# A change to a kernel

A Trainium2 kernel in raw Bass. Each change is traced through the code before it is run; then its result is given, and at the end why.

## The inputs

From the reference program:

~~~python
kernel_name = 'mk_gnn_preln_d2_gnn_r8_3ab9ff'
~~~

The reference program's inputs, by name, type and shape:

~~~text
x: float32 [12500, 64]
src: int32 [400000]
dst: int32 [400000]
edge_attr_64: float32 [400000, 64]
edge_weight: float32 [400000]
L0_gnn_W: float32 [64, 64]
L0_gnn_b: float32 [64]
L1_gnn_global_attr: float32 [512, 64]
L1_gnn_W1: float32 [192, 64]
L1_gnn_b1: float32 [64]
L1_gnn_W2: float32 [64, 64]
L1_gnn_b2: float32 [64]
L1_gnn_W3: float32 [64, 64]
L1_gnn_b3: float32 [64]
L1_gnn_g1: float32 [64]
L1_gnn_bt1: float32 [64]
L1_gnn_g2: float32 [64]
L1_gnn_bt2: float32 [64]
L1_gnn_g3: float32 [64]
L1_gnn_bt3: float32 [64]
~~~

## The kernel

This version passes the check below. Parts that the changes do not touch are left out, as marked.

~~~python
import concourse.bass as bass
from concourse import mybir
from contextlib import ExitStack
N = 12500
E = 400000
D = 64
P = 128
B = -(-N // P)
LAST = N - (B - 1) * P
NPAD = B * P
W = D + 1
T = 25
TT = E // P
CS = TT // T
ST = 5
KS = T // ST
KB = ST * B
UB = 5
HU = 7
HV = 16
HT = 15
HP = -(-(TT + T) // HT) * HT
HG = 42 * HT
HS = -(-HP // HG)
HR = HU * HT
HC = HV * HT
TG = 13
CA = 77
EG = CA * P * TG
TA = 18
NT = (E - EG) // P
NB = NT // TA
SPAN = 7
KEY = SPAN * B
KH = KEY // 2
RA = TA * SPAN
BI = 5
NI = CS // UB - 2
XB = 2
TB = BI * TA
RB = max(CA, NB)
UNIT = 1024
UT = UNIT // P
NU = -(-E // UNIT)
NL = 35
LR = 7
PPC = 7
NP = 2 * NL * PPC + LR
PR = 7
ON_ACT = (1, 3, 5, 8, 10, 12)
LEAD = 3
AHEAD = PPC - 5
CW = -(-TG // 3)
BY_ACT = [n % (2 * PPC) in ON_ACT for n in range(2 * PPC + LEAD)]
MADE = [BY_ACT[0:n + 1].count(BY_ACT[n]) for n in range(2 * PPC + LEAD)]
A_BANK = [(0, 1, 2, 5, 7)[n % 5] for n in range(30)] + [0, 1, 2, 5, 0, 1]
A_PREV = [max([m for m in range(n) if A_BANK[m] == A_BANK[n]], default=None) for n in range(2 * TA)]
LAST_7 = max(n for n in range(2 * TA) if A_BANK[n] == 7)
P_BANK = [(2, 3, 5, 6, 7)[j % 5] for j in range(2 * PPC)]
P_BACK = [min(d for d in range(1, 2 * PPC + 1) if P_BANK[(j - d) % (2 * PPC)] == P_BANK[j]) for j in range(2 * PPC)]
NG = 7
GB = B // NG
GC = GB * D
GP = GB // 2
COLS = B // 2 * P
BAD = P - LAST
H0 = 4 * P
H1 = GC - H0
OUTSIDE = 16384.0
EPS = 1e-5
assert HU * HV >= B and HT % ST == 0
assert CS * T == TT and TT * P == E and EG + NB * TA * P == E and RA <= P and NB == BI * NI + 1 + XB and TB <= P and TA % 3 == 0
assert UB * (NI + 2) == CS and UB == BI and NP - LR + 2 >= NU + B - 1 and 2 * NL + 6 < CA
assert 2 * PPC % LR == 0 and 2 * PPC % PR == 0 and not BY_ACT[0] and CA % 2 == 1
def gnn_kernel(nc, x, src, dst, ea, ew, w0, b0, gattr, w1, b1, w2, b2, w3, b3, g1, bt1, g2, bt2, g3, bt3, out):
    f32, bf16, f16, i32 = mybir.dt.float32, mybir.dt.bfloat16, mybir.dt.float16, mybir.dt.int32
    ALU, ACT, AX = mybir.AluOpType, mybir.ActivationFunctionType, mybir.AxisListType
# ... lines 78 to 85 left out
    h_tab = nc.dram_tensor("h_tab", [NPAD, D], f32).ap()
    sorted_d = nc.dram_tensor("sorted_d", [NU * UNIT, W], f32).ap()
    units_v = sorted_d.rearrange("(r j) d -> r (j d)", j=UT)
    base_d = nc.dram_tensor("base_d", [RB, 2], f32).ap()
    basei_d = nc.dram_tensor("basei_d", [RB, 2], i32).ap()
    cnt_d = nc.dram_tensor("cnt_d", [1, NPAD], f32).ap()
    rec_d = nc.dram_tensor("rec_d", [1, NPAD], f32).ap()
    ctx = ExitStack()
    with ctx:
        def sb(name, shape, dt=f32):
            return ctx.enter_context(nc.sbuf_tensor(name, shape, dt))
        def sem(name):
            return ctx.enter_context(nc.semaphore(name))
        VT = sb("VT", [P, (B + 1) * P])
        AT = sb("AT", [P, (B + 1) * P])
        Hs = sb("Hs", [P, B * D])
        S1 = sb("S1", [P, HP // 2 + 1 + UB * T * W])
        A = VT[:, 0:B * RA]
        A_out = A.rearrange("p (h r) -> p h r", r=RA)
        X1 = Hs
        X2 = Hs
        DB = (HU + HV) * HG // 2
        dst_all = AT[0:CA, DB:DB + P * TG].bitcast(i32)
        dst_rest = AT[0:NB, DB + P * TG:DB + P * TG + P * TA].bitcast(i32)
        EB = HP // 2 + 1
# ... lines 111 to 115 left out
        LB = 2 * TG * D + TG * P
        ld = S1[:, LB:LB + LR * UT * W].rearrange("p (q t w) -> p q t w", q=LR, t=UT)
        PB = LB + LR * UT * W
# ... lines 119 to 122 left out
        cmask = AT[0:HR, 12230:12230 + HC]
        hots_u = [a[:, 0:HU * HG // 2].bitcast(bf16).rearrange("p (g k t) -> p g k t", k=HU, t=HT) for a in (VT, AT)]
        hots_v = [a[:, HU * HG // 2:DB].bitcast(bf16).rearrange("p (g k t) -> p g k t", k=HV, t=HT) for a in (VT, AT)]
        v_i = AT[:, DB:DB + TT].bitcast(i32)
        hi_i = VT[:, DB:DB + TT].bitcast(i32)
        v_b = VT[:, DB + TT:DB + TT + HP // 2 + 1].bitcast(bf16)[:, 0:HP]
        zrow = VT[0:NU * P - E // UT, 12100:12100 + UT * W]
        orow = VT[0:1, 11000:11000 + (B + 1) * ST]
        c1 = VT[0:B, 0:NP]
        c2 = VT[0:B, 1000:1000 + NP]
        Rl = AT[:, 0:COLS]
        sq_s = AT[:, COLS:2 * COLS]
        o_rows = VT[:, 0:NG * GC].rearrange("p (q n) -> p q n", q=NG)
        def pair_bufs(a):
            v = a.rearrange("p (k q n) -> p k q n", k=4, q=2)
            return v[:, 0], v[:, 1], v[:, 2], v[:, 3]
        hg1, xc1, sq1, hT1 = pair_bufs(VT[:, 3200:3200 + 8 * GC])
        hg2, xc2, sq2, hT2 = pair_bufs(S1[:, 0:8 * GC])
        csum = sb("csum", [HR, HV * ST])
        sel_u = sb("sel_u", [HR, HU])
# ... lines 143 to 151 left out
        O = sb("O", [P, KS, KB], f16)
# ... lines 153 to 168 left out
        ident = sb("ident", [P, P])
        fold = sb("fold", [P, P])
        before = sb("before", [P, P])
# ... lines 172 to 229 left out
        ct_i = S1[:, EB + 3300:EB + 3300 + HC].bitcast(i32)
        cmul = VT[0:HR, DB + 1000:DB + 1000 + HC]
        Wd = sb("Wd", [P, 5, P])
        Wo = sb("Wo", [D, P])
        w1c = sb("w1c", [D, P])
# ... lines 235 to 237 left out
        Ws = sb("Ws", [P, P])
        ln_s = sb("ln_s", [P, GB])
        ln_m = sb("ln_m", [P, GB])
        ln_v = sb("ln_v", [P, 2, GB])
        ln_r = sb("ln_r", [P, 2, GB])
        ln_q = sb("ln_q", [P, GB])
        eps_t = sb("eps_t", [P, 1])
        st = sb("st", [P, 16])
        bias = sb("bias", [P, 3])
        sums = sb("sums", [P, 16])
        PS = ctx.enter_context(nc.psum_tensor("PS", [P, 8 * 512], f32))
        def bank(n, width, parts_n=P):
            return PS[0:parts_n, n * 512:n * 512 + width]
        A_ps = [bank(n, KH) for n in A_BANK]
        rank_ps = [bank(4, KB), bank(7, KB)]
        MT_ps = [PS[n * D:(n + 1) * D, 5 * 512:5 * 512 + RA] for n in range(2)]
        MT_all = bank(5, RA)
        small_ps = PS[:, 3 * 512 + 448:3 * 512 + 464]
        M_ps = PS[0:RA, 3 * 512 + 128:3 * 512 + 192]
        aT_ps = bank(6, 5 * TB).rearrange("p (n t) -> p n t", t=TB)
        ab_ps = PS[0:RA, 6 * 512 + 5 * TB:6 * 512 + 5 * TB + BI]
        aw_ps = bank(3, P, D)
        iota_ps = bank(4, P)
        cnt_ps = bank(5, HC, HR)
        cntT_ps = bank(6, HU, HV * ST)
        ex_ps = bank(7, HV * ST, HU)
        tot_ps = PS[0:HU, 7 * 512 + 100:7 * 512 + 101]
        rb_ps = PS[0:HU, 7 * 512 + 102:7 * 512 + 103]
        row_ps = bank(4, (B + 1) * ST, 2)
        st_ps = PS[0:B, 6 * 512 + 20:6 * 512 + 22]
        cum_ps = PS[0:B, 6 * 512 + 16:6 * 512 + 17]
        beta_ps = bank(5, NP)
        dup_ps = bank(7, NP)
        win_ps = [bank(n, P) for n in (0, 1)]
        pair_ps = [bank(n, P, W) for n in P_BANK]
        f_ps = bank(7, P, D)
        T_ps = [PS[:, j * P:(j + 1) * P] for j in range(GP)]
        T_all = PS[:, 0:GC]
        V_ps = [PS[:, 1024 + j * P:1024 + (j + 1) * P] for j in range(GP)]
        V_all = PS[:, 1024:1024 + GC]
        Z_ps = [[bank(4, H0), bank(5, H1)], [bank(6, H0), bank(7, H1)]]
        E_ps = [[bank(5, H0), bank(6, H1)], [bank(2, H0), bank(3, H1)]]
        Y_ps = [PS[:, 0:GC], PS[:, 1024:1024 + GC]]
        s_in = sem("x_loaded")
        s_src = sem("src_loaded")
        s_w = sem("weights_loaded")
        s_da = sem("dst_loaded")
        s_zero = sem("zeros_ready")
        s_iota = sem("iotas_ready")
        s_const = sem("constants_ready")
        s_hi = sem("buckets_ready")
        s_hb = sem("buckets_narrowed")
        s_vb = sem("low_buckets_narrowed")
        s_hot = sem("digit_one_hots_ready")
        s_hp = sem("digit_one_hots_counted")
        s_cs2 = sem("streams_summed")
        s_ct = sem("digit_counts_product")
        s_ctT = sem("digit_counts_ready")
        s_ex = sem("row_prefixes_product")
        s_tu = sem("row_totals_ready")
# ... lines 298 to 364 left out
        s_ep = sem("edge_part_product")
        s_em = sem("edge_part_ready")
        s_na = sem("node_sums_added")
        s_a1 = sem("first_layer_activated")
        s_fok = sem("extra_buffers_free")
        s_fl = sem("extra_edges_loaded")
# ... lines 371 to 386 left out
        s_bp = sem("next_bias_product")
        s_wr = sem("next_weights_ready")
        s_b1 = sem("first_bias_ready")
        s_y = sem("normed_ready")
        s_yT = sem("normed_transposed")
        s_o = sem("out_rows_ready")
        s_out = [sem("out_stored_even"), sem("out_stored_odd")]
        cuts = [2 + (2 * UB - 2) * i // NG for i in range(NG + 1)]
        block = ctx.enter_context(nc.Block())
        @block.sync
        def _(sp):
            def load_rows(c, q):
                sp.dma_start(src_c[:, q, :], src_v[:, ds(c * T, T)]).then_inc(s_es[q], 16)
                sp.dma_start(es[:, q, :, 0:D],
                             ea_v[:, ds(c * T * D, T * D)].rearrange("p (t d) -> p t d", d=D)).then_inc(s_es[q], 16)
            def load_x(to):
                sp.dma_start(to[:, 0:(B - 1) * D].rearrange("p (b d) -> p b d", d=D),
                             x[0:(B - 1) * P, :].rearrange("(b p) d -> p b d", p=P)).then_inc(s_in, 16)
                sp.dma_start(to[0:LAST, (B - 1) * D:B * D], x[(B - 1) * P:N, :]).then_inc(s_in, 16)
            def load_batches(g, b, nb):
                sp.wait_ge(s_ak, g)
                for n in range(3):
                    a = tile_v[n][ds(b * TA, nb * TA), :]
                    sp.dma_start(arow_i[0:nb * TA, n, :], a.bitcast(i32) if n == 2 else a).then_inc(s_al, 16)
            def load_chunk(c, q):
                for to, a in zip((gsrc_i, gdst_i, gew), chunk_of):
                    sp.dma_start(to[:, q, 0:TG], a[ds(c * P, P), :]).then_inc(s_gm[q], 16)
            def refill(c, q, rounds):
                sp.wait_ge(s_sc[q], 16 * T * rounds)
                load_rows(c, q)
            sp.dma_start(src_i, src_v).then_inc(s_src, 16)
            sp.wait_ge(s_zero, 1)
            sp.dma_start(units_v[E // UT:NU * P, :], zrow).then_inc(s_da, 16)
            load_x(X1)
            for n, w in enumerate((w0, w1[0:D, :], w1[D:2 * D, :], w2, w3)):
                for o in (0, D):
                    sp.dma_start(Wd[o:o + D, n, o:o + D], w).then_inc(s_w, 16)
            sp.dma_start(Wo[:, D:P], w1[D:2 * D, :]).then_inc(s_w, 16)
            with nc.allow_non_contiguous_dma(reason="columns of 64 values"):
                for n, v in enumerate((b1, b2, b3, g1, g2, g3, bt1, bt2, bt3)):
                    for o in (0, D):
                        sp.dma_start(vecs[o:o + D, n:n + 1], v.rearrange("(d o) -> d o", o=1)).then_inc(s_w, 16)
                sp.dma_start(gcol[:, :], gattr[0:1, :].rearrange("o d -> d o")).then_inc(s_w, 16)
            for o in (0, D):
                sp.dma_start(w1c[:, o:o + D], w1[2 * D:3 * D, :]).then_inc(s_w, 16)
            sp.dma_start(brow[:, :], b0.rearrange("(o d) -> o d", o=1).broadcast_to([P, D])).then_inc(s_w, 16)
            load_chunk(0, 0)
            load_chunk(1, 1)
            for n in range(3):
                a = tile_v[n][0:TA, :]
                sp.dma_start(arow_i[0:TA, n, :], a.bitcast(i32) if n == 2 else a).then_inc(s_al, 16)
            sp.wait_ge(s_vb, 1)
            sp.wait_ge(s_const, 1)
# ... lines 440 to 444 left out
            for i in range(NG):
                if 0 < i <= UB:
                    refill(UB + i - 1, i - 1, 1)
                sp.wait_ge(s_Hs, i + 2)
                sp.dma_start(hv[:, i * GB:(i + 1) * GB, :],
                             Hs[:, i * GC:(i + 1) * GC].rearrange("p (b d) -> p b d", d=D)).then_inc(s_Ho[i % 2], 16)
                if i == 1:
                    sp.wait_ge(s_bs, 1)
# ... lines 453 to 469 left out
            def load_unit(p, q):
                r = sp.value_load(tau_i[0:1, ds(p, 1)], min_val=0, max_val=(NU - 1) * P)
                sp.dma_start(ld[:, q, :, :].rearrange("p t w -> p (t w)"), units_v[ds(r, P), :]).then_inc(s_ld[q], 16)
            def next_unit(p, q):
                sp.wait_ge(s_pp, p - LR + 1)
                load_unit(p, q)
            def next_chunk(c, q):
                sp.wait_ge(s_wp, c + 1)
                load_chunk(c, q)
            for p in range(LR):
                load_unit(p, p)
            with sp.Fori(0, NL) as i:
                for j in range(2 * PPC):
                    if j % PPC == AHEAD + 1:
                        next_chunk(2 * i + 2 + j // PPC, j // PPC)
                    next_unit(2 * PPC * i + LR + j, j % LR)
            for c in range(2 * NL + 2, CA):
                next_chunk(c, c % 2)
                if c == 2 * NL + 2:
                    sp.wait_ge(s_vt, 1)
                    sp.dma_start(cnt_d, VT[D:W, 0:NPAD]).then_inc(s_cs, 16)
                    sp.wait_ge(s_cs, 16)
                    sp.dma_start(cnt_s[:, :], cnt_d.rearrange("o (p f) -> (o p) f", p=P)).then_inc(s_cl, 16)
                    sp.wait_ge(s_rc, 1)
                    sp.dma_start(rec_d.rearrange("o (p f) -> (o p) f", p=P), cnt_s[:, :]).then_inc(s_rs, 16)
                    sp.wait_ge(s_rs, 16)
                    with nc.allow_non_contiguous_dma(reason="one row for 64 partitions"):
                        for q in range(2):
                            sp.dma_start(Hs[q * D:(q + 1) * D, :].rearrange("p (j n) -> p j n", n=P),
                                         rec_d.rearrange("o (j q n) -> o q j n", q=2, n=P)[:, q].broadcast_to([D, B // 2, P])).then_inc(s_rl, 16)
            sp.wait_ge(s_zero, 2)
            load_x(X2)
            sp.wait_ge(s_wa, CA + 2)
            extra = sp.value_load(nf_i[0:1, 0:1], min_val=0, max_val=CS)
            with sp.If(extra > 0), sp.Fori(0, extra) as i:
                sp.wait_ge(s_fok, i + 1)
                for to, a in zip((gsrc_i, gdst_i, gew), all_v):
                    sp.dma_start(to[:, 0, :], a[ds(i * P, P), :]).then_inc(s_fl, 16)
            o_v = out[0:(B - 1) * P, :].rearrange("(b p) d -> p b d", p=P)
            for i in range(NG):
                sp.wait_ge(s_o, i + 1)
                rows = o_rows[:, i, :].rearrange("p (b d) -> p b d", d=D)
                nb = GB if i < NG - 1 else GB - 1
                sp.dma_start(o_v[:, i * GB:i * GB + nb, :], rows[:, 0:nb, :]).then_inc(s_out[i % 2], 16)
            sp.dma_start(out[(B - 1) * P:N, :], o_rows[0:LAST, NG - 1, GC - D:GC]).then_inc(s_out[(NG - 1) % 2], 16)
            sp.wait_ge(s_out[0], 16 * 5)
            sp.wait_ge(s_out[1], 16 * 3)
        @block.gpsimd
        def _(pool):
# ... lines 519 to 529 left out
            g.iota(slot_i, pattern=[[0, TA], [1, SPAN]], base=0, channel_multiplier=0).then_inc(s_iota, 1)
            def scatter(c, q, by_step=False):
                if not by_step:
                    pool.wait_ge(s_pos, c + 1)
                pool.wait_ge(s_col, c + 1)
                pool.sem_inc(s_pace, 1)
                for t in range(T):
                    if by_step and t % ST == 0:
                        pool.wait_ge(s_p0, t // ST + 1)
                    pool.indirect_dma_start(
                        out=sorted_d, out_offset=bass.IndirectOffsetOnAxis(ap=sidx[:, q, t:t + 1], axis=0),
                        in_=es[:, q, t, :], in_offset=None).then_inc(s_sc[q], 16)
            def gather(c, q, rounds):
                pool.wait_ge(s_gm[q], 48 * rounds)
                pool.wait_ge(s_wp, c + 1)
                pool.sem_inc(s_pace, 1)
                for t in range(TG):
                    pool.indirect_dma_start(
                        out=gat[:, q, t * D:(t + 1) * D], out_offset=None, in_=h_tab,
                        in_offset=bass.IndirectOffsetOnAxis(ap=gsrc_i[:, q, t:t + 1], axis=0)).then_inc(s_g[q], 16)
# ... lines 550 to 558 left out
            pool.wait_ge(s_Ho[1], 16 * 3)
            with pool.Fori(0, CA // 2) as i:
                gather(2 * i, 0, i + 1)
                gather(2 * i + 1, 1, i + 1)
            gather(CA - 1, 0, CA // 2 + 1)
            pool.wait_ge(s_wa, CA + 2)
            extra = pool.value_load(nf_i[0:1, 0:1], min_val=0, max_val=CS)
            with pool.If(extra > 0), pool.Fori(0, extra) as i:
# ... lines 567 to 573 left out
        def _(act):
            def column(c, q, rounds):
                act.wait_ge(s_es[q], 32 * rounds)
                nc.scalar.activation(es[:, q, :, D], src_c[:, q, :], ACT.Identity, bias=ones[:, 0:1]).then_inc(s_col, 1)
            def square(n, xc, sq):
                act.wait_ge(s_xc, n + 1)
                nc.scalar.activation(sq, xc, ACT.Square).then_inc(s_sq, 1)
            def deviation(n, q):
                act.wait_ge(s_var, n + 1)
                nc.scalar.activation(ln_r[:, q, :], ln_v[:, q, :], ACT.Sqrt, bias=eps_t[:, :], scale=1.0 / D).then_inc(s_std, 1)
            def transposed_h(n, hT):
                act.wait_ge(s_hTp, n + 1)
                nc.scalar.copy(hT, T_all).then_inc(s_hTs, 1)
            def next_starts(m):
                act.wait_ge(s_R, m + 1)
                nc.scalar.copy(starts_r[:, :], rank_ps[KS % 2]).then_inc(s_nx, 1)
# ... lines 590 to 610 left out
            def tile_weights(b, k):
                for h in range(2):
                    act.wait_ge(s_ap, 2 * (TA * b + k) + h + 5)
                    nc.scalar.copy(A_out[:, h * (B // 2):(h + 1) * (B // 2), k * SPAN:(k + 1) * SPAN],
                                   A_ps[2 * k + h].rearrange("p (h d) -> p h d", d=SPAN)).then_inc(s_ke, 1)
            def batch_rows(b):
                act.wait_ge(s_Hd, b + 1)
                nc.scalar.copy(MT_sb[:, :], MT_all).then_inc(s_MT, 1)
            def batch_columns(b):
                act.wait_ge(s_Mp, b + 1)
                nc.scalar.copy(M_sb[0:RA, :], M_ps).then_inc(s_Ms, 1)
            def tiles(b, before):
                batch_rows(before)
                for k in range(TA):
                    tile_weights(b, k)
                    if k == 2:
                        batch_columns(before)
# ... lines 628 to 638 left out
            def pair(p, j, rounds):
                q = j % LR
                act.wait_ge(s_ld[q], 16 * rounds)
                nc.scalar.activation(nprel[:, MADE[j] % 2, :], ld[:, q, :, D], ACT.Identity, bias=bases2[:, ds(p, 1)], scale=-1.0)
                nc.scalar.drain()
                act.wait_ge(s_pa, p)
                for t in range(UT):
                    nc.scalar.activation(poh[j % PR][:, t * P:(t + 1) * P], iota_f[:, :], ACT.Abs,
                                         bias=nprel[:, MADE[j] % 2, t:t + 1])
                nc.scalar.drain()
                nc.scalar.activation(poh[j % PR], poh[j % PR], ACT.Relu, bias=ones[:, 0:1],
                                     scale=-1.0).then_inc(s_oha, 1)
            act.wait_ge(s_pt, 1)
            for j in range(LEAD):
                if BY_ACT[j]:
                    pair(j, j, 1)
            with act.Fori(0, NL) as i:
                for j in range(2 * PPC):
                    if BY_ACT[j + LEAD]:
                        pair(2 * PPC * i + j + LEAD, j + LEAD, 2 * PPC // LR * i + (j + LEAD) // LR + 1)
            act.wait_ge(s_b1, 1)
            def activate(to, z, n, col):
                return nc.scalar.activation(to, z, ACT.Relu, bias=bias[:, n:n + 1], accum_out=sums[:, col:col + 1])
            def activate_last(to, z, n, col):
                nc.scalar.activation(to[:, 0:H1 - BAD], z[:, 0:H1 - BAD], ACT.Relu, bias=bias[:, n:n + 1],
                                     accum_out=sums[:, col:col + 1])
                return nc.scalar.activation(to[0:D, H1 - BAD:H1], z[0:D, H1 - BAD:H1], ACT.Relu, bias=bias[0:D, n:n + 1],
                                            accum_out=sums[0:D, 15:16])
            def first_layer(i):
                for h in range(2):
                    act.wait_ge(s_z, 2 * i + h + 1)
                    (activate if 2 * i + h + 1 < 2 * NG else activate_last)(
                        Rl[:, i * GC + h * H0:i * GC + H0 + h * H1], Z_ps[0][h], 0, 2 * i + h).then_inc(s_a1, 1)
            square(NG, xc2[:, 0, :], sq2[:, 0, :])
            for i in range(NG):
                if i + 1 < NG:
                    q = (i + 1) % 2
                    square(NG + i + 1, xc2[:, q, :], sq2[:, q, :])
                deviation(NG + i, i % 2)
                if i:
                    first_layer(i - 1)
                transposed_h(NG + i, hT2[:, 0, :])
            first_layer(NG - 1)
            for n in range(3):
                if n:
                    act.wait_ge(s_wr, n)
                    for i in range(NG):
                        for h in range(2):
                            act.wait_ge(s_z, 2 * NG * n + 2 * i + h + 1)
                            (activate if 2 * i + h + 1 < 2 * NG else activate_last)(
                                Rl[:, i * GC + h * H0:i * GC + H0 + h * H1], Z_ps[i % 2][h], n, 2 * i + h).then_inc(s_r, 1)
                act.wait_ge(s_mean, n + 1)
                nc.scalar.activation(sq_s[:, 0:COLS - BAD], Rl[:, 0:COLS - BAD], ACT.Square, bias=st[:, 2:3],
                                     accum_out=st[:, 3:4])
                nc.scalar.activation(sq_s[0:D, COLS - BAD:COLS], Rl[0:D, COLS - BAD:COLS], ACT.Square,
                                     bias=st[0:D, 2:3], accum_out=st[0:D, 4:5]).then_inc(s_dev, 1)
                act.wait_ge(s_vs, n + 1)
                nc.scalar.activation(st[:, 7:8], st[:, 6:7], ACT.Sqrt, bias=eps_t[:, :], scale=1.0 / N).then_inc(s_sd, 1)
            act.wait_ge(s_bn, 3)
            for i in range(NG):
                if i >= 2:
                    act.wait_ge(s_yT, i - 1)
                nc.scalar.activation(hg2[:, i % 2, :], Rl[:, i * GC:(i + 1) * GC], ACT.Identity, bias=st[:, 11:12],
                                     scale=st[:, 9:10]).then_inc(s_y, 1)
        @block.vector
        def _(dve):
            V = nc.vector
            def fence():
                V.drain()
            def by_block(a):
                return a.rearrange("p (b d) -> p b d", d=D)
            V.memset(X1[:, (B - 1) * D:B * D], 0.0)
            V.memset(zrow, 0.0)
            V.memset(Wd[:, :, :], 0.0)
            V.memset(Wo[:, :], 0.0)
            V.memset(st[:, :], 0.0)
# ... lines 715 to 734 left out
            def constants():
# ... lines 736 to 748 left out
                V.tensor_copy(pmod_f[:, :], pmod_i[:, :])
                V.tensor_scalar(ident[:, :], iota_f[:, :], pid_f[:, :], None, ALU.is_equal)
                V.tensor_scalar(before[:, :], iota_f[:, :], pid_f[:, :], None, ALU.is_gt)
                V.tensor_scalar(before_h[:, :], iota_f[:, :], pid_f[:, :], None, ALU.is_gt)
# ... lines 753 to 756 left out
            def constants_used_from_counting():
                V.tensor_copy(pick[:, :, :], ident[0:HU, 0:HU].unsqueeze(2).broadcast_to([HU, HU, 2]))
                V.tensor_tensor(rt_f, rt_f, slot_m[:, 0:HR].unsqueeze(1).broadcast_to([P, 2, HR]), ALU.mult)
                fence()
# ... lines 761 to 780 left out
            def one_hots(m):
                for k in range(KS):
                    V.tensor_tensor(O[:, k, :].rearrange("p (b s) -> p b s", s=ST),
                                    iota_r[:, :].rearrange("p (b s) -> p b s", s=ST),
                                    hi_b[:, ds(m * T + k * ST, ST)].unsqueeze(1).broadcast_to([P, B, ST]),
                                    ALU.is_equal).then_inc(s_O, 1)
            def ranks(m, q, n, freed=None, by_step=False, evicted=None):
                dve.wait_ge(s_L, m + 1)
                if evicted is not None:
# ... lines 790 to 884 left out
            def mean_and_centre(xg, xc):
                V.tensor_reduce(ln_s[:, :], by_block(xg), AX.X, ALU.add)
                fence()
                V.tensor_scalar(ln_m[:, :], ln_s[:, :], 1.0 / D, None, ALU.mult)
                fence()
                V.tensor_tensor(by_block(xc), by_block(xg), ln_m[:, :].unsqueeze(2).broadcast_to([P, GB, D]),
                                ALU.subtract).then_inc(s_xc, 1)
            def normalise(n, q, xc, sq, hg):
                dve.wait_ge(s_sq, n + 1)
                V.tensor_reduce(ln_v[:, q, :], by_block(sq), AX.X, ALU.add).then_inc(s_var, 1)
                scale(n, q, xc, hg)
            def scale(n, q, xc, hg):
                dve.wait_ge(s_std, n + 1)
                V.reciprocal(ln_q[:, :], ln_r[:, q, :])
                fence()
                V.scalar_tensor_tensor(out=by_block(hg), in0=by_block(xc), scalar=0.0,
                                       in1=ln_q[:, :].unsqueeze(2).broadcast_to([P, GB, D]),
                                       op0=ALU.max, op1=ALU.mult).then_inc(s_h, 1)
            def table_rows(i):
                dve.wait_ge(s_Hp, i + 1)
                V.tensor_tensor(by_block(Hs[:, i * GC:(i + 1) * GC]), by_block(V_all),
                                brow[:, :].unsqueeze(1).broadcast_to([P, GB, D]), ALU.add).then_inc(s_Hs, 1)
            dve.wait_ge(s_in, 32)
            dve.wait_ge(s_w, 16 * 33)
            mean_and_centre(X1[:, 0:GC], xc1[:, 0, :])
# ... lines 910 to 992 left out
            def columns(g, b, nb):
                dve.wait_ge(s_at, g + 1)
                V.tensor_copy(acol[:, :].rearrange("p (n t) -> p n t", t=TB)[:, :, 0:nb * TA], aT_ps[:, 0:2, 0:nb * TA])
                V.tensor_scalar(rown[0:RA, 0:nb], ab_ps[:, 0:nb], slot_of[0:RA, :], None, ALU.add)
                fence()
                V.tensor_tensor(rown[0:RA, 0:nb], rown[0:RA, 0:nb],
                                bases[0:RA, :].rearrange("p (c f) -> p f c", f=2)[:, 1, ds(b, nb)], ALU.subtract)
                fence()
            def add_batch(b):
                to = dve.value_load(bases_i[0:1, ds(2 * b + 1, 1)], min_val=0, max_val=N - 1)
                dve.wait_ge(s_aw, b + 1)
                a = AT[0:D, ds(to, P)]
                V.tensor_tensor(a, a, aw_ps, ALU.add)
# ... lines 1006 to 1036 left out
            dve.wait_ge(s_Hd, NB)
            V.memset(VT[0:W, :], 0.0)
            V.tensor_copy(iota_ps, iota_i[:, :])
            fence()
            def chunk_places(c, q, rounds):
                dve.wait_ge(s_gm[q], 48 * rounds)
                V.tensor_copy(drel[:, 0:TG], gdst_i[:, q, 0:TG])
                fence()
                V.tensor_scalar(drel[:, 0:TG], drel[:, 0:TG], bases[:, ds(2 * c, 1)], outs[:, :], ALU.subtract, ALU.add)
                fence()
                dve.wait_ge(s_wp, c + 2)
            def chunk_weights(q, t0, t1):
                for t in range(t0, t1):
                    last = V.tensor_scalar(S_oh[:, t * P:(t + 1) * P], iota_f[:, :], drel[:, t:t + 1], gew[:, q, t:t + 1],
                                           ALU.is_equal, ALU.mult)
                return last
            def chunk(c, q, rounds):
                chunk_places(c, q, rounds)
                chunk_weights(q, 0, TG).then_inc(s_S, 1)
            def chunk_place(c):
                return dve.value_load(bases_i[0:1, ds(2 * c, 1)], min_val=0, max_val=N - 1)
            def add_chunk(c, q, to):
                dve.wait_ge(s_wp, c + 3)
                a = AT[0:D, ds(to, P)]
                V.tensor_tensor(a, a, win_ps[q][0:D, :], ALU.add)
                fence()
                V.tensor_tensor(a, a, win_ps[q][D:P, :], ALU.add).then_inc(s_wa, 1)
            def pair(p, j, rounds):
                q = j % LR
                dve.wait_ge(s_ld[q], 16 * rounds)
                V.tensor_scalar(prel[:, MADE[j] % 2, :], ld[:, q, :, D], bases2[:, ds(p, 1)], None, ALU.subtract)
                fence()
                V.tensor_tensor(poh[j % PR].rearrange("p (t i) -> p t i", i=P),
                                iota_ps.unsqueeze(1).broadcast_to([P, UT, P]),
                                prel[:, MADE[j] % 2, :].unsqueeze(2).broadcast_to([P, UT, P]), ALU.is_equal).then_inc(s_oh, 1)
            def pair_place(p):
                return dve.value_load(beta_i[0:1, ds(p, 1)], min_val=0, max_val=NPAD)
            def add_pair(p, j, to):
                dve.wait_ge(s_pp, p + 1)
                a = VT[0:W, ds(to, P)]
                V.tensor_tensor(a, a, pair_ps[j % (2 * PPC)], ALU.add).then_inc(s_pa, 1)
            for q in range(UB):
# ... lines 1079 to 1082 left out
            chunk(0, 0, 1)
            with dve.Fori(0, NL) as i:
                p0 = 2 * PPC * i
                to = pair_place(p0)
                for j in range(2 * PPC):
                    if j % PPC == AHEAD + 1:
                        window_to = chunk_place(2 * i + j // PPC)
                    if not BY_ACT[j + LEAD]:
                        pair(p0 + j + LEAD, j + LEAD, 2 * PPC // LR * i + (j + LEAD) // LR + 1)
                    pair_to = to
                    if j + 1 < 2 * PPC:
                        to = pair_place(p0 + j + 1)
                    if BY_ACT[j + LEAD]:
                        fence()
# ... lines 1097 to 1112 left out
            V.drain().then_inc(s_vt, 1)
            def edge_part(i):
                for h in range(2):
                    dve.wait_ge(s_ep, 2 * i + h + 1)
                    V.tensor_tensor(VT[:, 2 * i * GC + h * H0:2 * i * GC + H0 + h * H1], E_ps[i % 2][h],
                                    Hs[:, i * GC + h * H0:i * GC + H0 + h * H1], ALU.mult).then_inc(s_em, 1)
            for c in range(2 * NL + 1, CA):
                add_chunk(c - 1, (c - 1) % 2, chunk_place(c - 1))
                chunk(c, c % 2, c // 2 + 1)
                if c == 2 * NL + 1:
                    dve.wait_ge(s_cl, 16)
                    V.tensor_tensor(cnt_s[:, :], cnt_s[:, :], node_f[:, :], ALU.max)
                    fence()
                    V.reciprocal(cnt_s[:, :], cnt_s[:, :])
                    fence()
                    V.tensor_tensor(cnt_s[:, :], cnt_s[:, :], node_f[:, :], ALU.mult).then_inc(s_rc, 1)
                if c == 2 * NL + 3:
                    dve.wait_ge(s_rl, 32)
                    for i in range(2):
                        edge_part(i)
                if c == 2 * NL + 4:
                    for i in range(2, NG):
                        edge_part(i)
                    fence()
                    V.memset(X2[:, (B - 1) * D:B * D], 0.0)
                    V.drain().then_inc(s_zero, 1)
            add_chunk(CA - 1, 0, chunk_place(CA - 1))
            fence()
            extra = dve.value_load(nf_i[0:1, 0:1], min_val=0, max_val=CS)
            with dve.If(extra > 0), dve.Fori(0, extra) as i:
                dve.wait_ge(s_fl, 48 * i + 48)
                dve.wait_ge(s_fd, 16 * T * i + 16 * T)
                rows = xgat.rearrange("p (t d) -> p t d", d=D)
                V.tensor_tensor(rows, rows, gew[:, 0, :].unsqueeze(2).broadcast_to([P, T, D]), ALU.mult)
                V.tensor_copy(drel[:, :], gdst_i[:, 0, :])
                fence()
                with dve.Fori(0, B) as j:
                    dve.wait_ge(s_fm, i * B + j + 1)
                    V.tensor_tensor(Sx.rearrange("p (t i) -> p t i", i=P), iota_f[:, :].unsqueeze(1).broadcast_to([P, T, P]),
                                    drel[:, :].unsqueeze(2).broadcast_to([P, T, P]), ALU.is_equal).then_inc(s_fs, 1)
                    dve.wait_ge(s_fm, i * B + j + 2)
                    V.tensor_scalar(drel[:, :], drel[:, :], float(P), None, ALU.subtract)
                    a = AT[0:D, ds(j * P, P)]
                    V.tensor_tensor(a, a, f_ps, ALU.add)
                    fence()
                V.drain().then_inc(s_fok, 1)
            V.drain().then_inc(s_rest, 1)
            dve.wait_ge(s_in, 64)
            def centre(i):
                xg = X2[:, i * GC:(i + 1) * GC]
                dve.wait_ge(s_at2, i + 1)
                V.tensor_tensor(xg, xg, V_all, ALU.add).then_inc(s_na, 1)
                fence()
                mean_and_centre(xg, xc2[:, i % 2, :])
            centre(0)
            for i in range(NG):
                q = i % 2
                if i + 1 < NG:
                    centre(i + 1)
                dve.wait_ge(s_sq, NG + i + 1)
                V.tensor_reduce(ln_v[:, q, :], by_block(sq2[:, q, :]), AX.X, ALU.add).then_inc(s_var, 1)
                if i >= 2:
                    dve.wait_ge(s_hTp, NG + i - 1)
                scale(NG + i, q, xc2[:, q, :], hg2[:, q, :])
            for n in range(3):
                if n:
                    dve.wait_ge(s_r, 2 * NG * n)
                else:
                    dve.wait_ge(s_a1, 2 * NG)
                V.tensor_reduce(st[:, 0:1], sums[:, :], AX.X, ALU.add).then_inc(s_sum, 1)
                dve.wait_ge(s_tot, n + 1)
# ... lines 1184 to 1197 left out
                if n < 2:
                    V.tensor_scalar(Ws[:, :], Wd[:, 3 + n, :], st[:, 9:10], None, ALU.mult)
                    dve.wait_ge(s_bp, n + 1)
                    V.tensor_tensor(bias[:, n + 1:n + 2], small_ps[:, 4:5], vecs[:, n + 1:n + 2], ALU.add).then_inc(s_wr, 1)
            for i in range(NG):
                dve.wait_ge(s_yT, i + 1)
                V.tensor_tensor(o_rows[:, i, :], X2[:, i * GC:(i + 1) * GC], Y_ps[i % 2], ALU.add).then_inc(s_o, 1)
        @block.tensor
        def _(pe):
            mm = nc.tensor.matmul
            def transpose_h(hg):
                for j in range(GP):
                    last = nc.tensor.transpose(T_ps[j], hg[:, j * P:(j + 1) * P], ident[:, :])
                return last
            def table_product(i):
                pe.wait_ge(s_h, i + 1)
                transpose_h(hg1[:, i % 2, :]).then_inc(s_hTp, 1)
                pe.wait_ge(s_hTs, i + 1)
                pe.wait_ge(s_Hs, i + 1)
                for j in range(GP):
                    last = mm(V_ps[j], hT1[:, 0, j * P:(j + 1) * P], Wd[:, 0, :], start=True, stop=True)
                last.then_inc(s_Hp, 1)
            def starts_product(m, first=False):
                pe.wait_ge(s_O, KS * m + KS)
                if first:
                    mm(rank_ps[0], ones[0:1, :], starts_r[0:1, :], start=True, stop=False)
                else:
                    pe.wait_ge(s_X, m)
                    pe.wait_ge(s_nx, m)
                    mm(rank_ps[0], last_row[:, :], starts_r[:, :], start=True, stop=False)
                for k in range(KS):
                    last = mm(rank_ps[0], before_h[:, :], O[:, k, :], start=False, stop=(k == KS - 1))
                last.then_inc(s_L, 1)
            for i in range(HS):
# ... lines 1232 to 1239 left out
            pe.wait_ge(s_cs2, 1)
            mm(cntT_ps, csum[:, :], sel_u[:, :], start=True, stop=True).then_inc(s_ct, 1)
            pe.wait_ge(s_ctT, 1)
            mm(ex_ps, cntT[:, :], before[0:HV * ST, 0:HV * ST], start=True, stop=True)
            mm(tot_ps, cntT[:, :], ones[0:HV * ST, 0:1], start=True, stop=True).then_inc(s_ex, 1)
            pe.wait_ge(s_tu, 1)
            mm(rb_ps, before[0:HU, 0:HU], tot_u[:, 0:1], start=True, stop=True).then_inc(s_rb, 1)
            pe.wait_ge(s_ou, 1)
            for u in range(HU):
                w = min(HV * ST, (B + 1) * ST - u * HV * ST)
                last = mm(row_ps[:, u * HV * ST:u * HV * ST + w], pick[:, u, :], off_u[:, 0:w], start=True, stop=True)
            last.then_inc(s_ob, 1)
            pe.wait_ge(s_dig, 1)
            starts_product(0, first=True)
            for m in range(2):
                starts_product(m + 1)
# ... lines 1256 to 1260 left out
            pe.wait_ge(s_nr, 1)
            mm(st_ps[:, 0:1], orow[:, :].rearrange("p (b s) -> p b s", s=ST)[:, 0:B, 0], ones[0:1, 0:1], start=True, stop=True)
            mm(st_ps[:, 1:2], nrow[:, :], ones[0:1, 0:1], start=True, stop=True).then_inc(s_st, 1)
            pe.wait_ge(s_cn, 1)
            mm(cum_ps, before[0:B, 0:B], stf[:, 3:4], start=True, stop=True).then_inc(s_cu, 1)
            pe.wait_ge(s_cc, 1)
            mm(beta_ps, ones[0:B, :], c1, start=True, stop=True)
            mm(dup_ps, ones[0:B, :], c2, start=True, stop=True).then_inc(s_bp2, 1)
            pe.wait_ge(s_nw, 1)
            mm(small_ps[:, 6:7], ones[:, :], badf[:, 3:4], start=True, stop=True)
            mm(small_ps[:, 1:2], w1c[:, :], gcol[:, :], start=True, stop=True).then_inc(s_cum, 1)
            def transposed(g, nb):
                nt = nb * TA
                pe.wait_ge(s_ak, g + 1)
                mm(ab_ps[:, 0:nb], tile_of[0:nt, :], abatch[0:nt, 0:nb], start=True, stop=True)
                for n in range(5):
                    last = nc.tensor.transpose(aT_ps[:, n, 0:nt], arow[0:nt, n, :], ident[0:nt, 0:nt])
                last.then_inc(s_at, 1)
            def batch_columns(b):
                pe.wait_ge(s_MT, b + 1)
                mm(M_ps, MT_sb[:, :], fold[:, 0:D], start=True, stop=True).then_inc(s_Mp, 1)
            def batch_sum(b):
                pe.wait_ge(s_ro, b + 1)
                pe.wait_ge(s_Ms, b + 1)
                mm(aw_ps, M_sb[0:RA, :], roh[0:RA, :], start=True, stop=True).then_inc(s_aw, 1)
            def tiles(b, ranked, before=None, chunk=None):
                for k in range(TA):
# ... lines 1288 to 1306 left out
            def batch_rows(b, h0, h1):
                if h0 == 0:
                    pe.wait_ge(s_ke, 2 * TA * b + 2 * TA + 3)
                for h in range(h0, h1):
                    last = mm(MT_ps[h % 2], Hs[:, h * D:(h + 1) * D], A[:, h * RA:(h + 1) * RA], start=(h < 2), stop=(h >= B - 2))
                if h1 == B:
                    last.then_inc(s_Hd, 1)
# ... lines 1314 to 1331 left out
            def window(c, q, rounds):
                pe.wait_ge(s_S, c + 1)
                pe.wait_ge(s_g[q], 16 * TG * rounds)
                pe.wait_ge(s_wa, c + 1)
                for t in range(TG):
                    half = slice(t % 2 * D, t % 2 * D + D)
                    last = mm(win_ps[q][half, :], gat[:, q, t * D:(t + 1) * D], S_oh[:, t * P:(t + 1) * P],
                              start=(t < 2), stop=(t >= TG - 2))
                last.then_inc(s_wp, 1)
            def pair(p, j, made):
                pe.wait_ge(s_oha if BY_ACT[j] else s_oh, made)
                pe.wait_ge(s_pa, p + 6 - P_BACK[j % (2 * PPC)])
                for t in range(UT):
                    last = mm(pair_ps[j % (2 * PPC)], ld[:, j % LR, t, :], poh[j % PR][:, t * P:(t + 1) * P],
                              start=(t == 0), stop=(t == UT - 1))
                last.then_inc(s_pp, 1)
            pair(0, 0, 1)
            with pe.Fori(0, NL) as i:
                for j in range(2 * PPC):
                    pair(2 * PPC * i + j + 1, j + 1, BY_ACT[0:2 * PPC].count(BY_ACT[j + 1]) * i + MADE[j + 1])
                    if j % PPC == AHEAD - 1:
                        window(2 * i + j // PPC, j // PPC, i + 1)
            pair(2 * PPC * NL + 1, 1, BY_ACT[0:2 * PPC].count(BY_ACT[1]) * NL + MADE[1])
            def edge_part(i):
                ve = VT[0:D, i * GB * P:(i + 1) * GB * P].rearrange("p (j q n) -> p j q n", q=2, n=P)
                for h, (j0, j1) in enumerate(((0, H0 // P), (H0 // P, GP))):
                    if i >= 2:
                        pe.wait_ge(s_em, 2 * i + h - 3)
                    z = E_ps[i % 2][h].rearrange("p (j n) -> p j n", n=P)
                    mm(z, Wd[0:D, 2, :], ve[:, j0:j1, 0, :], start=True, stop=False)
                    mm(z, Wo[:, :], ve[:, j0:j1, 1, :], start=False, stop=True).then_inc(s_ep, 1)
            for c in range(2 * NL, CA):
                window(c, c % 2, c // 2 + 1)
                if c == 2 * NL + 2:
                    pe.wait_ge(s_vt, 1)
                    for i in range(2):
                        edge_part(i)
                if c == 2 * NL + 3:
                    for i in range(2, NG):
                        edge_part(i)
            extra = pe.value_load(nf_i[0:1, 0:1], min_val=0, max_val=CS)
            with pe.If(extra > 0), pe.Fori(0, extra) as i:
                with pe.Fori(0, B) as j:
                    pe.wait_ge(s_fs, i * B + j + 1)
                    for t in range(T):
                        last = mm(f_ps, xgat[:, t * D:(t + 1) * D], Sx[:, t * P:(t + 1) * P], start=(t == 0), stop=(t == T - 1))
                    last.then_inc(s_fm, 1)
            pe.wait_ge(s_rest, 1)
            def node_sums(i):
                for b in range(GB):
                    last = nc.tensor.transpose(V_all[:, b * D:(b + 1) * D], AT[0:D, (i * GB + b) * P:(i * GB + b + 1) * P],
                                               ident[0:D, 0:D])
                last.then_inc(s_at2, 1)
            def first_layer(i):
                pe.wait_ge(s_h, NG + i + 1)
                transpose_h(hg2[:, i % 2, :]).then_inc(s_hTp, 1)
                pe.wait_ge(s_hTs, NG + i + 1)
                for h in range(2):
                    if i:
                        pe.wait_ge(s_a1, 2 * i + h - 1)
                    mm(Z_ps[0][h], Wd[:, 1, :], hT2[:, 0, h * H0:H0 + h * H1], start=True, stop=False)
                    mm(Z_ps[0][h], ident[:, :], VT[:, 2 * i * GC + h * H0:2 * i * GC + H0 + h * H1],
                       start=False, stop=True).then_inc(s_z, 1)
            node_sums(0)
            pe.wait_ge(s_na, 1)
            node_sums(1)
            for i in range(NG):
                if i + 2 < NG:
                    pe.wait_ge(s_na, i + 2)
                    node_sums(i + 2)
                first_layer(i)
            for n in range(3):
                if n:
                    pe.wait_ge(s_wr, n)
                    for i in range(NG):
                        for h in range(2):
                            if i >= 2:
                                pe.wait_ge(s_r, 2 * NG * (n - 1) + 2 * i + h - 3)
                            mm(Z_ps[i % 2][h], Ws[:, :], Rl[:, i * GC + h * H0:i * GC + H0 + h * H1], start=True, stop=True).then_inc(s_z, 1)
                pe.wait_ge(s_sum, n + 1)
                mm(small_ps[:, 2:3], fold[:, :], st[:, 0:1], start=True, stop=True).then_inc(s_tot, 1)
                pe.wait_ge(s_vp, n + 1)
                mm(small_ps[:, 3:4], fold[:, :], st[:, 5:6], start=True, stop=True).then_inc(s_vtot, 1)
                if n < 2:
                    pe.wait_ge(s_bn, n + 1)
                    mm(small_ps[:, 4:5], Wd[:, 3 + n, :], st[:, 11:12], start=True, stop=True).then_inc(s_bp, 1)
            for i in range(NG):
                pe.wait_ge(s_y, i + 1)
                if i >= 2:
                    pe.wait_ge(s_o, i - 1)
                for j in range(GP):
                    last = nc.tensor.transpose(Y_ps[i % 2][:, j * P:(j + 1) * P], hg2[:, i % 2, j * P:(j + 1) * P], ident[:, :])
                last.then_inc(s_yT, 1)
_INS = ["x", "src", "dst", "edge_attr_64", "edge_weight", "L0_gnn_W", "L0_gnn_b", "L1_gnn_global_attr",
        "L1_gnn_W1", "L1_gnn_b1", "L1_gnn_W2", "L1_gnn_b2", "L1_gnn_W3", "L1_gnn_b3",
        "L1_gnn_g1", "L1_gnn_bt1", "L1_gnn_g2", "L1_gnn_bt2", "L1_gnn_g3", "L1_gnn_bt3"]
def kernel(**inputs):
    import numpy as np
    import concourse.bacc as bacc
    from concourse.bass_utils import run_bass_kernel_spmd
    nc = bacc.Bacc("TRN2", target_bir_lowering=False, num_devices=1)
    arrays, args = {}, []
    for name in _INS:
        a = np.ascontiguousarray(inputs[name])
        arrays[f"in_{name}"] = a
        args.append(nc.dram_tensor(f"in_{name}", a.shape, mybir.dt.from_np(a.dtype), kind="ExternalInput").ap())
    out = nc.dram_tensor("out_0", (N, D), mybir.dt.float32, kind="ExternalOutput").ap()
# ... lines 1439 to 1442 left out
~~~

## The check

Each version is built for the chip and then run in the instruction-level simulator with its race detector on. The run must end, and the outputs must be finite and agree with the reference within bounds. A version can fail by a data race, a semaphore race, a deadlock, NaN or inf, wrong values, a read of memory that it has not written, or a refusal by the build. The simulator fills memory that was never written with NaN and refuses most reads of bytes that still belong to an earlier tile.

## Change 1, to the kernel above

~~~diff
--- before.py
+++ after.py
@@ -59,6 +59,8 @@
 P_BANK = [(2, 3, 5, 6, 7)[j % 5] for j in range(2 * PPC)]
 P_BACK = [min(d for d in range(1, 2 * PPC + 1) if P_BANK[(j - d) % (2 * PPC)] == P_BANK[j]) for j in range(2 * PPC)]
 NG = 7
+EDGE_CHUNK = [2 * NL + 2 + i // 2 for i in range(NG)]
+XG = 4
 GB = B // NG
 GC = GB * D
 GP = GB // 2
@@ -399,9 +401,10 @@
                 sp.dma_start(src_c[:, q, :], src_v[:, ds(c * T, T)]).then_inc(s_es[q], 16)
                 sp.dma_start(es[:, q, :, 0:D],
                              ea_v[:, ds(c * T * D, T * D)].rearrange("p (t d) -> p t d", d=D)).then_inc(s_es[q], 16)
-            def load_x(to):
-                sp.dma_start(to[:, 0:(B - 1) * D].rearrange("p (b d) -> p b d", d=D),
-                             x[0:(B - 1) * P, :].rearrange("(b p) d -> p b d", p=P)).then_inc(s_in, 16)
+            def load_x(to, b0, b1):
+                sp.dma_start(to[:, b0 * D:b1 * D].rearrange("p (b d) -> p b d", d=D),
+                             x[b0 * P:b1 * P, :].rearrange("(b p) d -> p b d", p=P)).then_inc(s_in, 16)
+            def load_last_x(to):
                 sp.dma_start(to[0:LAST, (B - 1) * D:B * D], x[(B - 1) * P:N, :]).then_inc(s_in, 16)
             def load_batches(g, b, nb):
                 sp.wait_ge(s_ak, g)
@@ -417,7 +420,8 @@
             sp.dma_start(src_i, src_v).then_inc(s_src, 16)
             sp.wait_ge(s_zero, 1)
             sp.dma_start(units_v[E // UT:NU * P, :], zrow).then_inc(s_da, 16)
-            load_x(X1)
+            load_x(X1, 0, B - 1)
+            load_last_x(X1)
             for n, w in enumerate((w0, w1[0:D, :], w1[D:2 * D, :], w2, w3)):
                 for o in (0, D):
                     sp.dma_start(Wd[o:o + D, n, o:o + D], w).then_inc(s_w, 16)
@@ -497,8 +501,11 @@
                         for q in range(2):
                             sp.dma_start(Hs[q * D:(q + 1) * D, :].rearrange("p (j n) -> p j n", n=P),
                                          rec_d.rearrange("o (j q n) -> o q j n", q=2, n=P)[:, q].broadcast_to([D, B // 2, P])).then_inc(s_rl, 16)
+            sp.wait_ge(s_em, 2 * XG)
+            load_x(X2, 0, XG * GB)
             sp.wait_ge(s_zero, 2)
-            load_x(X2)
+            load_x(X2, XG * GB, B - 1)
+            load_last_x(X2)
             sp.wait_ge(s_wa, CA + 2)
             extra = sp.value_load(nf_i[0:1, 0:1], min_val=0, max_val=CS)
             with sp.If(extra > 0), sp.Fori(0, extra) as i:
@@ -668,7 +675,7 @@
                 for h in range(2):
                     act.wait_ge(s_z, 2 * i + h + 1)
                     (activate if 2 * i + h + 1 < 2 * NG else activate_last)(
-                        Rl[:, i * GC + h * H0:i * GC + H0 + h * H1], Z_ps[0][h], 0, 2 * i + h).then_inc(s_a1, 1)
+                        Rl[:, i * GC + h * H0:i * GC + H0 + h * H1], Z_ps[i % 2][h], 0, 2 * i + h).then_inc(s_a1, 1)
             square(NG, xc2[:, 0, :], sq2[:, 0, :])
             for i in range(NG):
                 if i + 1 < NG:
@@ -1128,11 +1135,10 @@
                     V.tensor_tensor(cnt_s[:, :], cnt_s[:, :], node_f[:, :], ALU.mult).then_inc(s_rc, 1)
                 if c == 2 * NL + 3:
                     dve.wait_ge(s_rl, 32)
-                    for i in range(2):
+                for i in range(NG):
+                    if EDGE_CHUNK[i] == c - 1:
                         edge_part(i)
-                if c == 2 * NL + 4:
-                    for i in range(2, NG):
-                        edge_part(i)
+                if EDGE_CHUNK[NG - 1] == c - 1:
                     fence()
                     V.memset(X2[:, (B - 1) * D:B * D], 0.0)
                     V.drain().then_inc(s_zero, 1)
@@ -1157,8 +1163,9 @@
                     fence()
                 V.drain().then_inc(s_fok, 1)
             V.drain().then_inc(s_rest, 1)
-            dve.wait_ge(s_in, 64)
             def centre(i):
+                if i in (0, XG):
+                    dve.wait_ge(s_in, 48 if i == 0 else 80)
                 xg = X2[:, i * GC:(i + 1) * GC]
                 dve.wait_ge(s_at2, i + 1)
                 V.tensor_tensor(xg, xg, V_all, ALU.add).then_inc(s_na, 1)
@@ -1352,6 +1359,9 @@
                     if j % PPC == AHEAD - 1:
                         window(2 * i + j // PPC, j // PPC, i + 1)
             pair(2 * PPC * NL + 1, 1, BY_ACT[0:2 * PPC].count(BY_ACT[1]) * NL + MADE[1])
+            def busy_product(n):
+                for _ in range(n):
+                    mm(bank(4, 512), ident[:, :], Wd.rearrange("p n m -> p (n m)")[:, 0:512], start=True, stop=True)
             def edge_part(i):
                 ve = VT[0:D, i * GB * P:(i + 1) * GB * P].rearrange("p (j q n) -> p j q n", q=2, n=P)
                 for h, (j0, j1) in enumerate(((0, H0 // P), (H0 // P, GP))):
@@ -1364,11 +1374,11 @@
                 window(c, c % 2, c // 2 + 1)
                 if c == 2 * NL + 2:
                     pe.wait_ge(s_vt, 1)
-                    for i in range(2):
+                for i in range(NG):
+                    if EDGE_CHUNK[i] == c:
                         edge_part(i)
-                if c == 2 * NL + 3:
-                    for i in range(2, NG):
-                        edge_part(i)
+                if c < CA - 1:
+                    busy_product(6)
             extra = pe.value_load(nf_i[0:1, 0:1], min_val=0, max_val=CS)
             with pe.If(extra > 0), pe.Fori(0, extra) as i:
                 with pe.Fori(0, B) as j:
@@ -1383,14 +1393,16 @@
                                                ident[0:D, 0:D])
                 last.then_inc(s_at2, 1)
             def first_layer(i):
+                for h in range(2):
+                    if i >= 2:
+                        pe.wait_ge(s_a1, 2 * i + h - 3)
+                    mm(Z_ps[i % 2][h], ident[:, :], VT[:, 2 * i * GC + h * H0:2 * i * GC + H0 + h * H1],
+                       start=True, stop=False)
                 pe.wait_ge(s_h, NG + i + 1)
                 transpose_h(hg2[:, i % 2, :]).then_inc(s_hTp, 1)
                 pe.wait_ge(s_hTs, NG + i + 1)
                 for h in range(2):
-                    if i:
-                        pe.wait_ge(s_a1, 2 * i + h - 1)
-                    mm(Z_ps[0][h], Wd[:, 1, :], hT2[:, 0, h * H0:H0 + h * H1], start=True, stop=False)
-                    mm(Z_ps[0][h], ident[:, :], VT[:, 2 * i * GC + h * H0:2 * i * GC + H0 + h * H1],
+                    mm(Z_ps[i % 2][h], Wd[:, 1, :], hT2[:, 0, h * H0:H0 + h * H1],
                        start=False, stop=True).then_inc(s_z, 1)
             node_sums(0)
             pe.wait_ge(s_na, 1)
~~~

### Trace

1. The hunks, in order.
 - Constants: `EDGE_CHUNK` = [72, 72, 73, 73, 74, 74, 75] and `XG = 4`.
 - `load_x` takes a block range, and `load_last_x` is split off. Both increment `s_in`.
 - The X1 load uses the two new functions.
 - The X2 load becomes three DMAs: blocks 0 to 55 after `s_em` 8, then blocks 56 to 96 and the last block after `s_zero` 2.
 - ACT `first_layer` reads `Z_ps[i % 2]`, which is banks 4/5 or 6/7.
 - DVE edge parts are spread by `EDGE_CHUNK[i] == c - 1`. The memset and `s_zero` move to c = 76.
 - `centre` waits `s_in` 48 at i = 0 and 80 at i = 4, in place of one wait for 64.
 - PE gains `busy_product`, which writes bank 4 and reads `ident` and `Wd`.
 - PE edge parts follow `EDGE_CHUNK`, and six busy products follow each of chunks 70 to 75.
 - PE `first_layer` puts the identity product first, with `start=True, stop=False`, and alternates banks.

2. X1 load. Two DMAs add 32 to `s_in`, and DVE waits `s_in` 32 before `mean_and_centre(X1...)`. That wait needs all increments outstanding at that point, so the count is exact.

3. Edge parts: can the spreading deadlock? GB = 14, GC = 896, H0 = 512, H1 = 384.
 - First trip, c = 72. PE does window(72), waits `s_vt`, then parts 0 and 1 give `s_ep` 4. DVE at c = 73 does `add_chunk(72)`, `chunk(73)`, waits `s_rl` 32, then parts 0 and 1 give `s_em` 4.
 - Middle, c = 73. PE window(73) needs `s_S` 74, which `chunk(73)` raised before the DVE edge parts. Part 2 waits `s_em` 1 and 2, part 3 waits 3 and 4. DVE does parts 2 and 3 at c = 74, giving `s_em` 8.
 - Last, c = 75. Part 6 waits `s_em` 9 and 10, which part 4 raises on DVE at c = 75. DVE at c = 76 runs part 6 after `add_chunk(75)`, whose window precedes part 6 on PE.
 
 Each of these PE waits is met by a DVE step that needs no later PE work. `2 * i + h - 3` equals the number of halves finished through part i-2, half h, so the reuse of `E_ps[i % 2]` is covered.

4. Early X2 load: does it overwrite Hs values still needed? Parts 0 to 3 read Hs columns 0 to 3583. `load_x(X2, 0, XG * GB)` writes columns 0 to 56 * 64 = 3584. `sp.wait_ge(s_em, 2 * XG)` is 8, reached when part 3's second half has completed. SP reaches that wait after its chunk loop, whose last wait is `s_wp` 77, and parts 2 and 3 do not depend on SP going further. The range and the wait agree.

5. The rest of X2: blocks 56 to 96 and the last block are issued after `s_zero` 2, raised by a DVE drain after part 6 and the memset of the last block. The bytes are safe to overwrite then.

6. What does `s_in` mean at `centre(0)`? Call the three X2 DMAs A (blocks 0 to 55), B (blocks 56 to 96) and C (last block). `s_in` is 32 before them, and each adds 16.
 - SP issues A, then `sp.wait_ge(s_zero, 2)`, then B and C. It never waits on `s_in` for A.
 - `s_zero` 2 comes from DVE's `V.drain().then_inc(s_zero, 1)` after part 6. Nothing in that chain waits for A's data.
 - DVE then goes through `add_chunk(CA - 1, ...)`, the extra branch and `s_rest`, and waits `s_in` 48 in `centre(0)`. By that time B and C may already be issued.
 
 So A, B and C can be in flight together on one semaphore while the wait asks for only 16 of 48 increments. The Trainium skill's page on DMA says that a DMA's increment is posted by up to 16 engines that finish independently, that completion is not FIFO per issuing engine, and that with two DMAs in flight on one semaphore a partial threshold can pass before the earlier one has landed. For C, with 84 partitions as destination (LAST = 12500 - 97 * 128 = 84), fewer than 16 engines may take part, and the sequencer writes the remainder at once. The value 48 can therefore be made of A's first increments plus some of B's or C's.

 Does another wait close it? PE `node_sums(0)` raises `s_at2` and depends on `s_rest`, not on A. The `dve.wait_ge(s_at2, i + 1)` line gives no order with A. Between A's issue and `centre(0)` there is much work, so the values are likely to have landed in time. That is timing, not order. The wait of 80 at i = 4 is exact, since it needs all three. The older code waited once for 64 with two DMAs out, a total. The finding is a wait for 48 that different increments can meet, on every schedule in which A's completion is not established before B is issued, and no code line establishes it.

7. `busy_product`: does bank 4 have another user? `iota_ps = bank(4, P)` is read by DVE in `pair` as `iota_ps.unsqueeze(1)`. PE consumes pairs 0 to 491, while DVE's loop at i = 34, j = 13 makes pair 476 + 16 = 492 (`BY_ACT[16]` is false, 16 % 14 = 2). PE never waits for pair 492. It reaches the first busy product after window(70), which waits `s_S` 71 and `s_wa` 71.
 - If chunk 70's final weights are issued after that pair on DVE, `s_S` 71 follows the read on an in-order engine. If they are issued at j = 12, nothing printed orders the bank 4 write after the read.
 - Lines 1097 to 1112, which hold the chunk pieces, are left out. `CW` = 5 gives three pieces, and `AHEAD = PPC - 5` fits pieces at j % 7 = 4, 5, 6, ending at j = 13 after the pair. That is an inference, so the place stays a possible PSUM race, not an established one.
 
 The operands are otherwise legal: moving width 512 fp32, output one bank, `Wd` memset and loaded with DVE waiting `s_w` 528. `Wd.rearrange` is called on the tensor itself, where the printed code slices first, and no printed line shows it failing.

8. `first_layer`: are the open groups safe?
 - Identity products open banks 4/5 or 6/7 with `start=True`. The transposes go to banks 0 and 1, and `node_sums` to 2 and 3. No other `start` touches the open banks before the `start=False` product.
 - At i = 2, h = 0 the wait is `s_a1` 1, which ACT raises for i = 0, h = 0 in its i = 1 trip. At i = 6 the waits are 9 and 10, raised for i = 4. ACT's trip i-1 performs `first_layer(i-2)` before `transposed_h(i-1)`, so there is no cycle.
 - The VT rows read earlier were written before DVE's `s_rest`. Banks 6 and 7 have earlier users `E_ps` and `f_ps`, both finished before `s_rest`.
 - ACT reads the same `Z_ps[i % 2]`. In layer 1, PE waits `s_wr`, so both pairs of banks are free.

9. Weighing. The edge schedule, the Hs overwrite and the alternating Z banks hold. The bank 4 read of pair 492 is earlier in time but rests on hidden lines and probably closes. The wait on `s_in` for 48 with three unordered DMAs behind the same semaphore does not depend on a hidden line. The forecast is a semaphore race at `centre(0)`, with the bank 4 race as the alternative.

Verdict before the run: it fails with a semaphore race (chance of passing: 10 in 100).

### Result

The version failed with a semaphore race.

~~~text
SemaphoreRace: DVE (I-6840) waits for semaphore $100 x_loaded >= 48, which can be met by SP (I-756) (incremented it to 48) and also by SP (I-759) (incremented it to 80): on hardware the wait may pass after either.
~~~

## Trying a fix

Step 6 found it. In the message, SP I-756 raises `x_loaded` (`s_in`) to 48: blocks 0 to 55. SP I-759 raises it to 80: the last block. DVE I-6840 is the wait of 48 in `centre(0)`. SP must see the first load complete before issuing the other two.

~~~diff
--- before.py
+++ after.py
@@ -505,4 +505,5 @@
             load_x(X2, 0, XG * GB)
             sp.wait_ge(s_zero, 2)
+            sp.wait_ge(s_in, 48)
             load_x(X2, XG * GB, B - 1)
             load_last_x(X2)
~~~

At the new wait only the first X2 load is outstanding, so 48 is exact, and both later loads are ordered after the increments that `centre(0)` counts. The wait of 80 still takes the full total. SP waits for its own issued DMA, so no cycle arises, and the early load remains. The remaining risk is the bank 4 write of `busy_product` against the DVE read for pair 492, which likely closes in the left-out lines. Chance of passing: 85 in 100.

The patched version passed the check.

The run confirms that the wait of 48 now passes only after the first X2 load; the patched version was not run on a chip. The patch cures the fault and gives up the overlap of that load with the two later ones. "SP must see the first load complete" is too strong: a semaphore of its own for that load would also do. "Likely closes", of bank 4, guesses at left-out lines, and no run tested `busy_product` alone.

## Why change 1 failed

The deciding rule is on the Trainium skill's DMA page: with two DMAs in flight on one semaphore, a partial count does not show that the earlier one has landed. An increment that a wait does not count is safe once it is ordered after those counted.

The original kernel waited once for 64, the full total. Its earlier wait for 32 precedes on DVE the `s_zero` 2 that released the X2 loads. By that page a chip could be harmed too: `centre(0)` could add to old bytes in `Hs`. That was not run.

The trace in hindsight. Step 6 decided it: "A, B and C can be in flight together on one semaphore while the wait asks for only 16 of 48 increments". Steps 4 and 8 hold as well. Recounted: `LAST` = 84, `XG * GB * D` = 3584 columns, last DVE pair 14 × 34 + 13 + 3 = 492, part 6 waits 9 and 10.

Step 7 rested on left-out lines for where the pieces of chunk 70 are issued. The patched version still has `busy_product` on bank 4, the spread edge parts and the alternating `Z_ps`, and no fault in them was reported, so the doubts of step 7 are settled for the simulator only; a chip was not run.

To carry over. When one bulk DMA is split into pieces that keep a shared semaphore, check for each partial wait whether a later piece can be issued before the earlier one is known to have landed. If it can, the partial count does not name the earlier piece.
